# A change to a kernel

A Trainium2 kernel in raw Bass. Each change is traced through the code before it is run; then its result is given, and at the end why.

## The inputs

From the reference program:

~~~python
kernel_name = 'mk_gps_d2_gnn_r8_f89f3c'
~~~

The reference program's inputs, by name, type and shape:

~~~text
x: float32 [1250, 512]
src: int32 [21250]
dst: int32 [21250]
edge_weight: float32 [21250]
L0_gnn_Wp0: float32 [512, 512]
L0_gnn_bp0: float32 [512]
L0_gnn_Wl0: float32 [512, 512]
L0_gnn_bl0: float32 [512]
L0_gnn_Wr0: float32 [512, 512]
L0_gnn_g0: float32 [512]
L0_gnn_be0: float32 [512]
L0_gnn_Wp1: float32 [512, 512]
L0_gnn_bp1: float32 [512]
L0_gnn_Wl1: float32 [512, 512]
L0_gnn_bl1: float32 [512]
L0_gnn_Wr1: float32 [512, 512]
L0_gnn_g1: float32 [512]
L0_gnn_be1: float32 [512]
L0_gnn_Wp2: float32 [512, 512]
L0_gnn_bp2: float32 [512]
L0_gnn_Wl2: float32 [512, 512]
L0_gnn_bl2: float32 [512]
L0_gnn_Wr2: float32 [512, 512]
L0_mix_Wq: float32 [512, 512]
L0_mix_bq: float32 [512]
L0_mix_Wk: float32 [512, 512]
L0_mix_bk: float32 [512]
L0_mix_Wv: float32 [512, 512]
L0_mix_bv: float32 [512]
L0_mix_Wo: float32 [512, 512]
L0_mix_bo: float32 [512]
L0_mix_W1: float32 [512, 256]
L0_mix_b1: float32 [256]
L0_mix_W2: float32 [256, 512]
L0_mix_b2: float32 [512]
L0_mix_g1: float32 [512]
L0_mix_be1: float32 [512]
L0_mix_g2: float32 [512]
L0_mix_be2: float32 [512]
L0_ffn_Wg: float32 [512, 8]
L0_ffn_W1: float32 [8, 512, 256]
L0_ffn_b1: float32 [8, 256]
L0_ffn_W2: float32 [8, 256, 512]
L0_ffn_b2: float32 [8, 512]
L1_gnn_Wm: float32 [512, 256]
L1_gnn_bm: float32 [256]
L1_gnn_W1: float32 [512, 128]
L1_gnn_b1: float32 [128]
L1_gnn_gamma: float32 [128]
L1_gnn_beta: float32 [128]
L1_gnn_W2: float32 [128, 512]
L1_gnn_b2: float32 [512]
L1_mix_W_qkv: float32 [1536, 512]
L1_mix_W_proj: float32 [512, 512]
L1_mix_b_proj: float32 [512]
L1_ffn_Wr_sp: float32 [512, 8]
L1_ffn_br_sp: float32 [8]
L1_ffn_Wr_fq: float32 [512, 8]
L1_ffn_br_fq: float32 [8]
L1_ffn_Ws1: float32 [512, 256]
L1_ffn_bs1: float32 [256]
L1_ffn_Ws2: float32 [256, 512]
L1_ffn_bs2: float32 [512]
L1_ffn_W1_sp: float32 [8, 512, 256]
L1_ffn_b1_sp: float32 [8, 256]
L1_ffn_W2_sp: float32 [8, 256, 512]
L1_ffn_b2_sp: float32 [8, 512]
L1_ffn_W1_fq: float32 [8, 512, 256]
L1_ffn_b1_fq: float32 [8, 256]
L1_ffn_W2_fq: float32 [8, 256, 512]
L1_ffn_b2_fq: float32 [8, 512]
~~~

## The kernel

This version passes the check below. Parts that the changes do not touch are left out, as marked.

~~~python
from contextlib import ExitStack
import numpy as np
import concourse.bass as bass
from concourse import mybir
ALU = mybir.AluOpType
ACT = mybir.ActivationFunctionType
F32 = mybir.dt.float32
F32R = mybir.dt.float32r
BF16 = mybir.dt.bfloat16
I32 = mybir.dt.int32
I16 = mybir.dt.int16
X_AXIS = mybir.AxisListType.X
N = 1250
D = 512
TP = 125
NT = N // TP
KC = D // 128
CH = [(0, 500), (500, 500), (1000, 250)]
# ... lines 19 to 27 left out
HEADS = 8
# ... lines 29 to 32 left out
EPS = 1e-6
# ... lines 34 to 39 left out
AT_XX = AT_RAW + UNIT
# ... lines 41 to 51 left out
ROWS = ["bk", "bv", "bo", "mg1", "mbe1", "mb2", "mg2", "mbe2", "bp0", "bl0", "g0", "be0",
        "bp1", "bl1", "g1", "be1", "bp2", "bl2", "gnnA", "gnnB", "gnnb2", "bproj", "bs2"]
NROW = 5
COLS = {"bq": 0, "mb1": 4, "fb1": 6, "bs1": 6 + 2 * E0}
NCOL = 8 + 2 * E0
E = 8
ST = 128
# ... lines 59 to 64 stand in the diff
        self.free = 0
        self.a = 0
        self.d = 0
        self.stage = 0
        self.seq = 0
        self.unit = 0
# ... lines 71 to 74 left out
def program(nc, A, out):
    ctx = ExitStack()
    with ctx:
        def sb(name, shape, dt=F32):
            return ctx.enter_context(nc.sbuf_tensor(name, shape, dt))
        def sem(name):
            return ctx.enter_context(nc.semaphore(name))
# ... lines 82 to 86 left out
        ps = ctx.enter_context(nc.psum_tensor("ps", [128, 8, 512], F32))
# ... lines 88 to 97 left out
        XH = f32r_at("XH", AT_XX, [128, KC, N])
        XL = f32r_at("XL", AT_XX + KC * N, [128, KC, N])
        HH = f32r_at("HH", AT_XX + 2 * KC * N, [128, 2, N])
        HL = f32r_at("HL", AT_XX + 2 * KC * N + 2 * N, [128, 2, N])
# ... lines 102 to 106 left out
        V = sb("V", [128, 4, 512])
        rows = sb("rows", [128, NROW, D])
        BC = sb("BC", [128, 2, N])
# ... lines 110 to 113 left out
        ident = sb("ident", [128, 128])
        ones2 = sb("ones", [128, 2])
        ones = ones2[:, 0:1].to_broadcast([128, 128])
        mask_h = sb("mask_h", [128, KC, HEADS])
        mask_p = sb("mask_p", [128, 128])
        small = sb("small", [128, SMALL])
        R1t = R1[0:TP, :].rearrange("p (t d) -> p t d", t=NT)
        R2t = R2[0:TP, :].rearrange("p (t d) -> p t d", t=NT)
# ... lines 122 to 125 left out
        A2t = A2[0:TP, :].rearrange("p (t d) -> p t d", t=NT)
        A1c = A1[:, 0:KC * N].rearrange("p (k n) -> p k n", k=KC)
        A2c = A2[:, 0:KC * N].rearrange("p (k n) -> p k n", k=KC)
        Q0c = at(AT_Q, KC * N).rearrange("p (k n) -> p k n", k=KC)
        X0t = at(AT_XX, NT * D)[0:TP, :].rearrange("p (t d) -> p t d", t=NT)
# ... lines 131 to 143 left out
        rinv = sm(NT)
        valid = sm(NT)
        kvb = BC[:, 0, 0:512].rearrange("p (c e) -> p c e", c=KC)
        blkA = sm(KC * HEADS)
        blkB = sm(KC * HEADS)
        ksc = sm(KC)
        qsc = sm(KC)
        acc12 = sm(12)
        acc12b = sm(12)
        LG0 = _at[0]
        s80 = [sm(80) for _ in range(5)]
# ... lines 155 to 157 left out
        mtop = sm(80)
        gate = sm(20)
        epsc = sm(1)
# ... lines 161 to 166 left out
        MfA = A3[0:TP, :].rearrange("p (t d) -> p t d", t=NT)
        MfB = R1[0:TP, 0:NT * 256].rearrange("p (t d) -> p t d", t=NT)
# ... lines 169 to 198 left out
        slotf = bc(2 * NT)
        sloti = bc(2 * NT).bitcast(I32)
        wk = bc(160)
        backi = bc(6).bitcast(I32)
# ... lines 203 to 208 stand in the diff
        wst = [R2[0:TP, NT * 128 * i:NT * 128 * (i + 1)].rearrange("p (t e) -> p t e", t=NT) for i in range(2)]
        wtst = [R2[:, NT * 128 * (2 + i):NT * 128 * (2 + i) + N] for i in range(2)]
        _g = [AT_XX]
        def gr(k, p=128):
# ... lines 213 to 253 left out
        psum_full = sem("psum_full")
        psum_free = sem("psum_free")
        act_out = sem("act_out")
        dve_out = sem("dve_out")
        act_seq = sem("act_seq")
        dve_seq = sem("dve_seq")
# ... lines 260 to 269 left out
        oh_ready = sem("oh_ready")
        oh_used = sem("oh_used")
        bounds_ready = sem("bounds_ready")
        blk_full = sem("blk_full")
# ... lines 274 to 279 stand in the diff
        route_consts = sem("route_consts")
        onehot_ready = sem("onehot_ready")
        slot_ready = sem("slot_ready")
        tile_experts = sem("tile_experts")
# ... lines 284 to 306 left out
        def bank(j):
            return ps[:, j % 8, :]
        def end_stage(eng, n, k=3):
            n.stage += 1
            eng.drain().then_inc(stage_done, 1)
            eng.wait_ge(stage_done, 3 * n.stage)
        def row(name, w=D, o=0):
            return rows[0:TP, ROW_SLOT[name], o:o + w]
        def heads_dot(pe, n, qT, blk, eps):
# ... lines 316 to 329 left out
        def rows_attn(pe, n, qT):
            for t in range(NT):
                j = n.full
                pe.wait_ge(psum_free, j - 7)
                for c in range(KC):
                    last = pe.matmul(bank(j)[0:TP, 128 * c:128 * c + 128], lhsT=qT[:, c, TP * t:TP * t + TP],
                                     rhs=kvb[:, c, :], start=True, stop=True, skip_group_check=True)
                last.then_inc(psum_full, 1)
                n.full += 1
        def weighted_sums(pe, n, which):
            j = n.full
            pe.wait_ge(psum_free, j - 7)
            for c in range(KC):
                for t in range(NT):
                    last = pe.matmul(bank(j)[:, 8 * c:8 * c + 8], lhsT=R1t[:, t, 128 * c:128 * c + 128],
                                     rhs=s80[which][0:TP, 8 * t:8 * t + 8], start=t == 0, stop=t == NT - 1,
                                     skip_group_check=True)
            last.then_inc(psum_full, 1)
            n.full += 1
        def gate_logits(pe, n, o, w):
            j = n.full
            pe.wait_ge(psum_free, j - 7)
            for t in range(NT):
                s = slice(TP * t, TP * t + TP)
                mms = []
                for k in range(KC):
                    mms += [(XH[:, k, s], wgH[:, k, o:o + w]), (XH[:, k, s], wgL[:, k, o:o + w]),
                            (XL[:, k, s], wgH[:, k, o:o + w])]
                for i, (l, r) in enumerate(mms):
                    last = pe.matmul(bank(j)[0:TP, w * t:w * t + w], lhsT=l, rhs=r, start=i == 0,
# ... lines 360 to 365 stand in the diff
                    for i in range(4)]
        def graph_pe(pe, n):
            pe.wait_ge(bounds_ready, 1)
            pe.transpose(ps[0:128, 0, 0:TP], dstf[:, 0:128], ident[0:TP, 0:TP])
            pe.transpose(ps[0:NCH - 128, 1, 0:TP], dstf[:, 128:NCH], ident[0:TP, 0:TP]).then_inc(turn_full, 1)
            pe.wait_ge(bounds_ready, 2)
            pe.transpose(ps[0:2 * NB, 2, 0:128], bnd_v[:, 0, :, :].rearrange("p b two -> p (b two)"), ident[:, :])
            pe.transpose(ps[0:2 * NB, 2, 128:NCH],
                         bnd_v[0:NCH - 128, 1, :, :].rearrange("p b two -> p (b two)"),
                         ident[0:NCH - 128, 0:NCH - 128]).then_inc(turn_full, 1)
            pe.wait_ge(bounds_ready, 3)
            pe.transpose(ps[0:1, 3, 0:2 * NB], bnd_c[0:2 * NB, 0:1], ident[0:2 * NB, 0:2 * NB]).then_inc(turn_full, 1)
# ... lines 378 to 391 left out
            for b in range(NB):
# ... lines 393 to 397 left out
                def visits(c, start):
                    for i in range(VIS):
                        pe.wait_ge(oh_ready, pe.snap(chunks) + 1)
                        for t in range(NT):
                            last = pe.matmul(ps[:, 3 * (b % 2) + t // 4, 128 * (t % 4):128 * (t % 4) + 128],
# ... lines 403 to 405 left out
                                             skip_group_check=True)
# ... lines 407 to 694 left out
        def _(pe):
            n = Counts()
            def job(mms):
                j = n.full
                if j >= 8:
                    pe.wait_ge(psum_free, j - 7)
                last = None
                for i, (o, l, r) in enumerate(mms):
                    last = pe.matmul(o, lhsT=l, rhs=r, start=(i == 0), stop=(i == len(mms) - 1),
                                     skip_group_check=True)
                last.then_inc(psum_full, 1)
                n.full += 1
            def unit():
                u = n.unit
                pe.wait_ge(w_ready, u + 1)
                return wH[u % 2], wL[u % 2]
            def unit_done():
                n.unit += 1
                pe.drain().then_inc(w_used, 1)
            def gemm_cols(XHs, XLs, K, WHv, WLv, M, ready=None):
                for (c0, w) in CH:
                    for m in range(M):
                        o = bank(n.full)[:, 0:w]
                        mms = []
                        for k in range(K):
                            a, b = WHv[:, k, 128 * m:128 * m + 128], WLv[:, k, 128 * m:128 * m + 128]
                            mms += [(o, a, XHs[:, k, c0:c0 + w]), (o, b, XHs[:, k, c0:c0 + w]),
                                    (o, a, XLs[:, k, c0:c0 + w])]
                        job(mms)
# ... lines 724 to 734 left out
            def v4(w):
                return w.rearrange("p (k n) -> p k n", k=KC)
# ... lines 737 to 746 left out
            def turn_back(srcT):
                for t in range(NT):
                    j = n.full
                    if j >= 8:
                        pe.wait_ge(psum_free, j - 7)
                    for k in range(KC):
                        last = pe.transpose(bank(j)[0:TP, 128 * k:128 * k + 128],
                                            srcT[:, k, TP * t:TP * t + TP], ident[:, :])
                    last.then_inc(psum_full, 1)
                    n.full += 1
            def end():
                end_stage(pe, n)
            def normed(k=1):
                n.d += k
            def x_to_cols(src):
                turn(src)
                end()
# ... lines 764 to 820 left out
            for l in range(3):
                for _ in range(2):
                    H_, L_ = unit()
# ... lines 824 to 831 left out
                H_, L_ = unit()
# ... lines 833 to 857 left out
            pe.matmul(bank(n.full)[:, :], lhsT=lgs2[0:E0, :], rhs=b2f[0:E0, :], start=True, stop=True,
                      skip_group_check=True).then_inc(psum_full, 1)
            n.full += 1
            end()
            def expert(steps=1):
                d0 = n.d
                H_, L_ = unit()
                gemm_cols(XH, XL, KC, H_[:, 0:1024].rearrange("p (k n) -> p k n", k=KC),
                          L_[:, 0:1024].rearrange("p (k n) -> p k n", k=KC), 2)
                hidden_ready = lambda t: pe.wait_ge(dve_out, d0 + 2 * steps * (1 + min(t // 4, 2)))
                gemm_rows(HH, HL, 2, H_[:, 1024:2048].rearrange("p (k n) -> p k n", k=2),
                          L_[:, 1024:2048].rearrange("p (k n) -> p k n", k=2), D, hidden_ready)
                unit_done()
                n.d += 6 * steps
            for e in range(E0):
                expert(2)
            end()
# ... lines 875 to 936 stand in the diff
                    s = i
                    pe.wait_ge(slab_loaded[s], 16 * (half + 1))
                    for m in range(2):
                        slab = slab_of(s)
                        src = MfA if half == 0 else MfB
                        job([(bank(n.full)[:, 0:w], src[:, t, 128 * m:128 * m + 128], slab[:, t, 0:w])
                             for t in range(NT)])
            end()
            H_, L_ = unit()
# ... lines 946 to 982 left out
            H_, L_ = unit()
# ... lines 984 to 1092 left out
        def _(act):
            n = Counts()
            def end():
                if n.rows:
                    act.wait_ge(rows_loaded, 16 * n.rows)
                end_stage(act, n)
# ... lines 1099 to 1106 left out
            def copies(k, dst, func=ACT.Copy):
                for i in range(k):
                    j = n.full + i
                    act.wait_ge(psum_full, j + 1)
                    o, src = dst(i, bank(j))
                    act.activation(o, src, func).then_inc(psum_free, 1)
                n.full += k
                n.free += k
            def split_cols(K=KC, XHd=None):
                XHd = XH if XHd is None else XHd
                for t in range(NT):
                    act.wait_ge(psum_full, n.full + t + 1)
                    act.activation(XHd[:, 0:K, TP * t:TP * t + TP],
                                   bank(n.full + t)[:, 0:TP * K].rearrange("p (k e) -> p k e", k=K), ACT.Copy)\
                       .then_inc(act_out, 1)
                n.full += NT
                n.free += NT
                n.a += NT
# ... lines 1125 to 1130 left out
            def skip(full, a=0, d=0):
                n.full += full
                n.free += full
                n.a += a
                n.d += d
# ... lines 1136 to 1233 left out
            act.wait_ge(dve_out, n.d + 1)
            act.activation(pr[0:TP, 0:80], lg[0:TP, 0:80], ACT.Exp).then_inc(act_out, 1)
# ... lines 1236 to 1241 left out
            for e in range(E0):
                i = 0
                for (c0, w) in CH:
                    for m in range(2):
                        bias = cols[:, COLS["fb1"] + 2 * e + m:COLS["fb1"] + 2 * e + m + 1]
                        act.wait_ge(psum_free, n.free + i + 1)
                        for s in range(2):
                            v = V[:, 2 * (i % 2) + s, 0:w]
                            act.activation(v, v, ACT.Gelu, bias=bias).then_inc(act_out, 1)
                        act.wait_ge(dve_out, n.d + 2 * i + 1)
                        act.activation(HH[:, m, c0:c0 + w], V[:, 2 * (i % 2), 0:w], ACT.Copy).then_inc(act_out, 1)
# ... lines 1253 to 1256 left out
            norm()
            def load_slab(i):
                half, (c0, w) = i // 3, CH[i % 3]
                act.dma_start(slab_of(i % 3)[:, :, 0:w],
# ... lines 1261 to 1313 stand in the diff
                for m in range(2):
                    q = 2 * i + m
                    if half == 0:
                        act.wait_ge(psum_free, n.free + q + 1)
                        src = V[:, q % 4, 0:w]
# ... lines 1319 to 1321 left out
                    act.activation(XH[:, 2 * half + m, c0:c0 + w], src, ACT.Copy).then_inc(act_out, 1)
# ... lines 1323 to 1345 left out
            for (c0, w) in CH:
                for m in range(2):
                    if i == 1:
                        act.wait_ge(dve_out, n.d + 1)
                        act.activation(pr[0:TP, :], lg[0:TP, :], ACT.Exp).then_inc(act_out, 1)
                    act.wait_ge(pa_full, i + 1)
                    if i >= 4:
                        act.wait_ge(dve_out, n.d + 1 + i - 3)
                    act.activation(V[:, i % 4, 0:w], ps[:, i % 4, 0:w], ACT.Gelu,
                                   bias=cols[:, base + m:base + m + 1]).then_inc(pa_free, 1)
# ... lines 1356 to 1383 left out
        def _(dve):
            n = Counts()
            def end():
                end_stage(dve, n)
            def own(ins):
                ins.then_inc(dve_seq, 1)
                n.seq += 1
            def settle():
                dve.wait_ge(dve_seq, n.seq)
            def skip(full, a=0, d=0):
                n.full += full
                n.free += full
                n.a += a
                n.d += d
            def split_cols(K=KC, Hd=None, Ld=None):
                Hd, Ld = (XH, XL) if Hd is None else (Hd, Ld)
                for t in range(NT):
                    s = slice(TP * t, TP * t + TP)
                    dve.wait_ge(act_out, n.a + t + 1)
                    dve.tensor_tensor(Ld[:, 0:K, s],
                                      bank(n.full + t)[:, 0:TP * K].rearrange("p (k e) -> p k e", k=K),
                                      Hd[:, 0:K, s].bitcast(F32), ALU.subtract).then_inc(psum_free, 1)
                skip(NT, NT)
# ... lines 1407 to 1442 left out
            def add_rows(dst, other):
                for t in range(NT):
                    dve.wait_ge(psum_full, n.full + t + 1)
                    dve.tensor_tensor(dst(t), bank(n.full + t)[0:TP, 0:dst(t).shape[1]], other(t), ALU.add)\
                       .then_inc(psum_free, 1)
                skip(NT)
            def per_head(t, s):
                return s[0:TP, 8 * t:8 * t + 8].unsqueeze(2).to_broadcast([TP, HEADS, 64])
            def heads(ap):
                return ap.rearrange("p (h e) -> p h e", h=HEADS)
            def c8(b):
                return b.rearrange("p (c h) -> p c h", c=KC)
# ... lines 1455 to 1497 left out
                dve.tensor_tensor(R1t[:, t, :], bank(n.full + t)[0:TP, :], row("bk"), ALU.add).then_inc(psum_free, 1)
# ... lines 1499 to 1656 left out
            dve.tensor_copy(V[0:TP, 0, :], bank(n.full)[0:TP, :]).then_inc(psum_free, 1)
            dve.wait_ge(psum_free, n.free + 1)
# ... lines 1659 to 1662 left out
            for e in range(E0):
                def g_tail(i):
                    c0, w = CH[i // 2]
                    v0, v1 = V[:, 2 * (i % 2), 0:w], V[:, 2 * (i % 2) + 1, 0:w]
                    dve.wait_ge(act_out, n.a + 3 * i + 2)
                    dve.tensor_tensor(v0, v0, v1, ALU.add).then_inc(dve_out, 1)
                    dve.wait_ge(act_out, n.a + 3 * i + 3)
                    dve.tensor_tensor(HL[:, i % 2, c0:c0 + w], v0, HH[:, i % 2, c0:c0 + w].bitcast(F32), ALU.subtract)\
                       .then_inc(dve_out, 1)
                for i in range(6):
                    c0, w = CH[i // 2]
                    dve.wait_ge(dve_out, n.d + 2 * (i - 1))
# ... lines 1675 to 1682 left out
                add_rows(lambda t: R2t[:, t, :], lambda t: R2t[:, t, :])
            dve.wait_ge(psum_free, n.free)
            end()
            norm(R2t, R1t)
# ... lines 1687 to 1777 stand in the diff
                dve.wait_ge(act_out, n.a + q + 1)
                own(dve.tensor_tensor(XL[:, q % 2, c0:c0 + w], V[:, q % 4, 0:w],
                                      XH[:, q % 2, c0:c0 + w].bitcast(F32), ALU.subtract))
            for q in range(6):
                c0, w = CH[q // 2]
# ... lines 1783 to 1788 left out
            for q in range(6, 12):
                c0, w = CH[q // 2 - 3]
                dve.wait_ge(act_out, n.a + q + 1)
                dve.tensor_tensor(XL[:, 2 + q % 2, c0:c0 + w], bank(n.full + q)[:, 0:w],
                                  XH[:, 2 + q % 2, c0:c0 + w].bitcast(F32), ALU.subtract).then_inc(psum_free, 1)
# ... lines 1794 to 1796 left out
            dve.wait_ge(psum_free, n.free)
# ... lines 1798 to 1804 left out
            for t in range(NT):
                v = V[0:TP, t % 4, :]
                dve.wait_ge(psum_full, n.full + t + 1)
                dve.tensor_tensor(v, bank(n.full + t)[0:TP, :], row("gnnb2"), ALU.add).then_inc(psum_free, 1)
                dve.wait_ge(psum_free, n.free + t + 1)
# ... lines 1810 to 1815 left out
            dve.sem_inc(head_done, 1)
# ... lines 1817 to 1986 left out
~~~

## The check

Each version is built for the chip and then run in the instruction-level simulator with its race detector on. The run must end, and the outputs must be finite and agree with the reference within bounds. A version can fail by a data race, a semaphore race, a deadlock, NaN or inf, wrong values, a read of memory that it has not written, or a refusal by the build. The simulator fills memory that was never written with NaN and refuses most reads of bytes that still belong to an earlier tile.

## Change 1, to the kernel above

~~~diff
--- before.py
+++ after.py
@@ -59,6 +59,18 @@
 NS = (N - E) // ST + E
 HEAD = 3
 SMALL = 776
+WIDE = 104
+MIX = ([("q", i) for i in range(12)] + [("head", i) for i in range(2)] + [("k", i) for i in range(12)]
+       + [("v", t) for t in range(3)] + [("shift", 0)] + [("dot", i) for i in range(3)]
+       + [("v", t) for t in range(3, 6)]
+       + [x for i in range(3) for x in [("bq", 4 * i + m) for m in range(4)] + [("v", 6 + i)]]
+       + [("bk", m) for m in range(4)] + [("v", 9), ("shift", 1)]
+       + [("source", 0)] + [("bk", 4 + m) for m in range(4)] + [("source", 1)]
+       + [("bk", 8 + m) for m in range(4)] + [("source", 2)] + [("g", t) for t in range(4)]
+       + [("shift", 2)] + [("sink", i) for i in range(3)] + [("g", t) for t in range(4, 10)]
+       + [("back", t) for t in range(10)] + [("comp", 0)] + [("bf", i) for i in range(12)] + [("kv", 0)]
+       + [("x", i) for i in range(12)] + [("p", t) for t in range(10)] + [("rinv", i) for i in range(3)])
+MJ = {name: j for j, name in enumerate(MIX)}
 class Counts:
     def __init__(self):
         self.full = 0
@@ -203,6 +215,13 @@
         mgate = bc(6)
         itok = bc(NT)
         assert _bc[0] <= N
+        blkQ = small[:, LG0:LG0 + 160].rearrange("p (c m) -> p c m", c=KC)
+        blkK = small[:, LG0 + 160:LG0 + 320].rearrange("p (c m) -> p c m", c=KC)
+        spread = [V[:, i, 0:KC * WIDE].rearrange("p (c m) -> p c m", c=KC) for i in range(2)]
+        head_of = [HL[0:WIDE, 0, 512 * i:512 * i + 512].rearrange("p (c e) -> p c e", c=KC) for i in range(2)]
+        shift = mtop[0:40, 16:19]
+        esum = mtop[32:40, 0:3]
+        etot = mtop[32:40, 3:4]
         slab_home = [at(AT_Q, NT * 500), A1[:, 0:NT * 500], A2[:, 0:NT * 500]]
         def slab_of(i):
             return slab_home[i][0:TP, :].rearrange("p (t e) -> p t e", t=NT)
@@ -274,6 +293,25 @@
         turn_full = sem("turn_full")
         turn_free = sem("turn_free")
         wst_stored = [sem(f"wst_stored{i}") for i in range(2)]
+        mx_full = sem("mx_full")
+        mx_free = [sem(f"mx_free{b}") for b in range(8)]
+        heads_spread = sem("heads_spread")
+        sums_ready = sem("sums_ready")
+        blk_ready = sem("blk_ready")
+        shift_ready = sem("shift_ready")
+        dot_ready = sem("dot_ready")
+        inv_ready = sem("inv_ready")
+        hi_ready = sem("hi_ready")
+        lo_ready = sem("lo_ready")
+        clip_ready = sem("clip_ready")
+        exp_ready = sem("exp_ready")
+        sig_ready = sem("sig_ready")
+        comp_ready = sem("comp_ready")
+        comp_rows = sem("comp_rows")
+        v_scaled = sem("v_scaled")
+        kvb_ready = sem("kvb_ready")
+        xh_ready = sem("xh_ready")
+        xl_ready = sem("xl_ready")
         zeroed = sem("zeroed")
         head_done = sem("head_done")
         bank_loaded = [sem(f"bank_loaded{g}") for g in range(2)]
@@ -360,6 +398,340 @@
                                      stop=i == len(mms) - 1, skip_group_check=True)
             last.then_inc(psum_full, 1)
             n.full += 1
+        def mx_bank(name):
+            return ps[:, MJ[name] % 8, :]
+        def mx_wait(eng, name):
+            eng.wait_ge(mx_full, MJ[name] + 1)
+            return mx_bank(name)
+        def mx_evacuated(eng, name):
+            eng.wait_ge(mx_free[MJ[name] % 8], MJ[name] // 8 + 1)
+        def mx_sem(name):
+            return mx_free[MJ[name] % 8]
+        def mix1_pe(pe, n, unit, unit_done):
+            n.mx = 0
+            def begin(name):
+                assert MIX[n.mx] == name, (MIX[n.mx], name)
+                j = n.mx
+                n.mx += 1
+                if j >= 8:
+                    pe.wait_ge(mx_free[j % 8], j // 8)
+                return ps[:, j % 8, :]
+            def cols_gemm(kind):
+                H_, L_ = unit()
+                H4, L4 = (w.rearrange("p (k n) -> p k n", k=KC) for w in (H_, L_))
+                for i in range(12):
+                    c0, w = CH[i // 4]
+                    f = slice(128 * (i % 4), 128 * (i % 4) + 128)
+                    o = begin((kind, i))[:, 0:w]
+                    for k in range(KC):
+                        pe.matmul(o, lhsT=H4[:, k, f], rhs=XH[:, k, c0:c0 + w], start=k == 0, stop=False,
+                                  skip_group_check=True)
+                        pe.matmul(o, lhsT=L4[:, k, f], rhs=XH[:, k, c0:c0 + w], start=False, stop=False,
+                                  skip_group_check=True)
+                        last = pe.matmul(o, lhsT=H4[:, k, f], rhs=XL[:, k, c0:c0 + w], start=False, stop=k == KC - 1,
+                                         skip_group_check=True)
+                    last.then_inc(mx_full, 1)
+                unit_done()
+            def rows_gemm(name, t, H4, L4, nw):
+                o = begin(name)[0:TP, 0:nw]
+                s = slice(TP * t, TP * t + TP)
+                for k in range(KC):
+                    pe.matmul(o, lhsT=XH[:, k, s], rhs=H4[:, k, 0:nw], start=k == 0, stop=False, skip_group_check=True)
+                    pe.matmul(o, lhsT=XH[:, k, s], rhs=L4[:, k, 0:nw], start=False, stop=False, skip_group_check=True)
+                    last = pe.matmul(o, lhsT=XL[:, k, s], rhs=H4[:, k, 0:nw], start=False, stop=k == KC - 1,
+                                     skip_group_check=True)
+                last.then_inc(mx_full, 1)
+            def shift_job(i, blks):
+                o = begin(("shift", i))[0:40, 0:2]
+                for blk in blks:
+                    for c in range(KC):
+                        last = pe.matmul(o, lhsT=blk[:, c, :], rhs=epsc.to_broadcast([128, 2]),
+                                         start=(blk is blks[0] and c == 0), stop=(blk is blks[-1] and c == KC - 1),
+                                         skip_group_check=True)
+                last.then_inc(mx_full, 1)
+            def dot_job(name, i, pairs):
+                c0, w = CH[i]
+                o = begin(name)[0:40, 0:w]
+                for p, (blk, xT) in enumerate(pairs):
+                    for c in range(KC):
+                        last = pe.matmul(o, lhsT=blk[:, c, :], rhs=xT[:, c, c0:c0 + w], start=(p == 0 and c == 0),
+                                         stop=(p == len(pairs) - 1 and c == KC - 1), skip_group_check=True)
+                last.then_inc(mx_full, 1)
+            def spread_job(kind, which, i):
+                c0, w = CH[i // 4]
+                pe.matmul(begin((kind, i))[:, 0:w], lhsT=head_of[which][:, i % 4, :], rhs=HH[0:WIDE, 0, c0:c0 + w],
+                          start=True, stop=True, skip_group_check=True).then_inc(mx_full, 1)
+            cols_gemm("q")
+            pe.wait_ge(heads_spread, 1)
+            for i in range(2):
+                o = begin(("head", i))
+                for c in range(KC):
+                    last = pe.transpose(o[0:WIDE, 128 * c:128 * c + 128], spread[i][:, c, :], ident[:, :])
+                last.then_inc(mx_full, 1)
+            cols_gemm("k")
+            H_, L_ = unit()
+            Hv, Lv = (w.rearrange("p (k n) -> p k n", k=KC) for w in (H_, L_))
+            for t in range(3):
+                rows_gemm(("v", t), t, Hv, Lv, D)
+            pe.wait_ge(blk_ready, 2)
+            shift_job(0, [blkQ, blkK])
+            for i in range(3):
+                dot_job(("dot", i), i, [(blkQ, A1c), (blkK, A2c)])
+            for t in range(3, 6):
+                rows_gemm(("v", t), t, Hv, Lv, D)
+            for i in range(2):
+                mx_evacuated(pe, ("head", i))
+            for i in range(3):
+                pe.wait_ge(lo_ready, i + 1)
+                for m in range(4):
+                    spread_job("bq", 0, 4 * i + m)
+                rows_gemm(("v", 6 + i), 6 + i, Hv, Lv, D)
+            for m in range(4):
+                spread_job("bk", 1, m)
+            rows_gemm(("v", 9), 9, Hv, Lv, D)
+            unit_done()
+            pe.wait_ge(blk_ready, 3)
+            shift_job(1, [blkK])
+            for i in range(3):
+                dot_job(("source", i), i, [(blkK, A2c)])
+                if i < 2:
+                    for m in range(4):
+                        spread_job("bk", 1, 4 * i + 4 + m)
+            H_, L_ = unit()
+            Hg, Lg = (w[:, 0:1024].rearrange("p (k n) -> p k n", k=KC) for w in (H_, L_))
+            for t in range(4):
+                rows_gemm(("g", t), t, Hg, Lg, 256)
+            pe.wait_ge(blk_ready, 4)
+            shift_job(2, [blkQ])
+            for i in range(3):
+                dot_job(("sink", i), i, [(blkQ, A1c)])
+            for t in range(4, NT):
+                rows_gemm(("g", t), t, Hg, Lg, 256)
+            unit_done()
+            for t in range(NT):
+                o = begin(("back", t))
+                for k in range(KC):
+                    last = pe.transpose(o[0:TP, 128 * k:128 * k + 128], A2c[:, k, TP * t:TP * t + TP], ident[:, :])
+                last.then_inc(mx_full, 1)
+            pe.wait_ge(comp_ready, 1)
+            o = begin(("comp", 0))
+            for t in range(NT):
+                last = pe.transpose(o[0:TP, 8 * t:8 * t + 8], BC[32:40, 0, TP * t:TP * t + TP], ident[32:40, 32:40])
+            last.then_inc(mx_full, 1)
+            for i in range(12):
+                if i % 4 == 0:
+                    pe.wait_ge(lo_ready, 3 + i // 4 + 1)
+                spread_job("bf", 0, i)
+            o = begin(("kv", 0))
+            for t in range(NT):
+                mx_evacuated(pe, ("back", t))
+                pe.wait_ge(v_scaled, t + 1)
+                for c in range(KC):
+                    last = pe.matmul(o[:, 128 * c:128 * c + 128], lhsT=X0t[:, t, 128 * c:128 * c + 128],
+                                     rhs=R1t[:, t, 128 * c:128 * c + 128], start=(t == 0 and c == 0), stop=t == NT - 1,
+                                     skip_group_check=True)
+            last.then_inc(mx_full, 1)
+            pe.wait_ge(kvb_ready, 1)
+            for i in range(12):
+                c0, w = CH[i // 4]
+                pe.matmul(begin(("x", i))[:, 0:w], lhsT=kvb[:, i % 4, :], rhs=A1c[:, i % 4, c0:c0 + w], start=True,
+                          stop=True, skip_group_check=True).then_inc(mx_full, 1)
+            H_, L_ = unit()
+            Hp, Lp = (w.rearrange("p (k n) -> p k n", k=KC) for w in (H_, L_))
+            for t in range(NT):
+                pe.wait_ge(xl_ready, 4 * (1 + min(t // 4, 2)))
+                rows_gemm(("p", t), t, Hp, Lp, D)
+            unit_done()
+            for i, (c0, w) in enumerate(CH):
+                o = begin(("rinv", i))
+                for t in range(c0 // TP, (c0 + w) // TP):
+                    last = pe.matmul(o[:, TP * t - c0:TP * t - c0 + TP],
+                                     lhsT=rinv[0:TP, t:t + 1].to_broadcast([TP, 128]),
+                                     rhs=ident[0:TP, 0:TP], start=True, stop=True, skip_group_check=True)
+                last.then_inc(mx_full, 1)
+            assert n.mx == len(MIX)
+        def mix1_act(act, load_slab):
+            def sigmoids(kind, dst, sums):
+                for i in range(12):
+                    c0, w = CH[i // 4]
+                    o = mx_wait(act, (kind, i))
+                    act.activation(dst[:, i % 4, c0:c0 + w], o[:, 0:w], ACT.Sigmoid, accum_out=sums[:, i:i + 1])\
+                        .then_inc(mx_sem((kind, i)), 1)
+            def copy_v(t):
+                o = mx_wait(act, ("v", t))
+                act.activation(R1t[:, t, :], o[0:TP, :], ACT.Copy).then_inc(mx_sem(("v", t)), 1)
+            def copy_g(t):
+                o = mx_wait(act, ("g", t))
+                act.activation(MfA[:, t, :], o[0:TP, 0:256], ACT.Copy).then_inc(mx_sem(("g", t)), 1)
+            sigmoids("q", A1c, acc12)
+            for i in range(2):
+                o = mx_wait(act, ("head", i))
+                act.activation(head_of[i], o[0:WIDE, :].rearrange("p (c e) -> p c e", c=KC), ACT.Copy)\
+                    .then_inc(mx_sem(("head", i)), 1)
+            sigmoids("k", A2c, acc12b)
+            act.drain().then_inc(sums_ready, 1)
+            for t in range(3):
+                copy_v(t)
+            act.wait_ge(shift_ready, 1)
+            for i, (c0, w) in enumerate(CH):
+                o = mx_wait(act, ("dot", i))
+                act.activation(BC[0:40, 0, c0:c0 + w], o[0:40, 0:w], ACT.Identity, bias=shift[0:40, 0:1])\
+                    .then_inc(mx_sem(("dot", i)), 1)
+            for i, (c0, w) in enumerate(CH):
+                act.wait_ge(inv_ready, i + 1)
+                act.activation(HH[0:40, 0, c0:c0 + w], BC[0:40, 1, c0:c0 + w], ACT.Copy).then_inc(hi_ready, 1)
+            for t in range(3, NT):
+                copy_v(t)
+            act.wait_ge(shift_ready, 2)
+            for i, (c0, w) in enumerate(CH):
+                o = mx_wait(act, ("source", i))
+                act.activation(BC[32:40, 0, c0:c0 + w], o[32:40, 0:w], ACT.Identity, bias=shift[32:40, 1:2])\
+                    .then_inc(mx_sem(("source", i)), 1)
+            for t in range(4):
+                copy_g(t)
+            for i, (c0, w) in enumerate(CH):
+                act.wait_ge(clip_ready, i + 1)
+                act.activation(BC[32:40, 0, c0:c0 + w], BC[32:40, 0, c0:c0 + w], ACT.Exp, accum_out=esum[:, i:i + 1])
+            act.drain().then_inc(exp_ready, 1)
+            act.wait_ge(shift_ready, 3)
+            for i, (c0, w) in enumerate(CH):
+                o = mx_wait(act, ("sink", i))
+                act.activation(BC[0:8, 0, c0:c0 + w], o[0:8, 0:w], ACT.Sigmoid, bias=shift[0:8, 2:3])\
+                    .then_inc(mx_sem(("sink", i)), 1)
+            for t in range(4, NT):
+                copy_g(t)
+            for i, (c0, w) in enumerate(CH):
+                act.wait_ge(inv_ready, 3 + i + 1)
+                act.activation(HH[0:8, 0, c0:c0 + w], BC[0:8, 0, c0:c0 + w], ACT.Copy).then_inc(hi_ready, 1)
+            for t in range(NT):
+                o = mx_wait(act, ("back", t))
+                act.activation(X0t[:, t, :], o[0:TP, :], ACT.Copy).then_inc(mx_sem(("back", t)), 1)
+            for i in range(12):
+                c0, w = CH[i // 4]
+                o = mx_wait(act, ("bf", i))
+                act.activation(A2c[:, i % 4, c0:c0 + w], o[:, 0:w], ACT.Copy).then_inc(mx_sem(("bf", i)), 1)
+            load_slab(0)
+            for i in range(12):
+                c0, w = CH[i // 4]
+                mx_evacuated(act, ("x", i))
+                act.activation(XH[:, i % 4, c0:c0 + w], V[:, i % 4, 0:w], ACT.Copy).then_inc(xh_ready, 1)
+            load_slab(1)
+            load_slab(2)
+            act.wait_ge(xl_ready, 12)
+            for i, (c0, w) in enumerate(CH):
+                o = mx_wait(act, ("rinv", i))
+                act.activation(BC[:, 0, c0:c0 + w], o[:, 0:w], ACT.Copy).then_inc(mx_sem(("rinv", i)), 1)
+        def mix1_dve(dve, n, own, settle, row, heads, per_head):
+            def head_block(k, sums, blk, o):
+                own(dve.tensor_tensor(ksc, sums[:, 0:4], sums[:, 4:8], ALU.add))
+                settle()
+                own(dve.tensor_tensor(ksc, ksc, sums[:, 8:12], ALU.add))
+                settle()
+                dve.scalar_tensor_tensor(blk[:, :, o:o + 8], ksc.unsqueeze(2).to_broadcast([128, KC, HEADS]), EPS,
+                                         mask_h[:, :, :], ALU.add, ALU.mult).then_inc(blk_ready, 1)
+                dve.wait_ge(blk_ready, k)
+            def shift_out(i):
+                o = mx_wait(dve, ("shift", i))
+                dve.tensor_scalar(shift[:, i:i + 1], o[0:40, 0:1], EPS, None, ALU.add).then_inc(mx_sem(("shift", i)), 1)
+                mx_evacuated(dve, ("shift", i))
+                dve.sem_inc(shift_ready, 1)
+            def weighted(kind, xT, sums):
+                for i in range(12):
+                    c0, w = CH[i // 4]
+                    o = mx_wait(dve, (kind, i))
+                    if i >= 4:
+                        mx_evacuated(dve, (kind, i - 4))
+                    dve.scalar_tensor_tensor(V[:, i % 4, 0:w], o[:, 0:w], 1.0, xT[:, i % 4, c0:c0 + w], ALU.mult, ALU.mult,
+                                             accum_out=sums[:, i:i + 1]).then_inc(mx_sem((kind, i)), 1)
+                own(dve.drain())
+                settle()
+            for i in range(2):
+                own(dve.memset(V[:, i, 0:KC * WIDE], 0.0))
+            own(dve.memset(small[:, LG0:LG0 + 320], 0.0))
+            settle()
+            own(dve.tensor_copy(HH[32:64, 0, :], V[32:64, 1, 0:1].to_broadcast([32, N])))
+            settle()
+            for i in range(2):
+                for j in range(2):
+                    o = 32 * i + 64 * j
+                    own(dve.tensor_copy(spread[i][:, :, o:o + 8], mask_h[:, :, :]))
+            settle()
+            dve.sem_inc(heads_spread, 1)
+            own(dve.tensor_tensor(R2t, R2t, row("bproj").unsqueeze(1).to_broadcast([TP, NT, D]), ALU.add))
+            settle()
+            dve.wait_ge(sums_ready, 1)
+            head_block(1, acc12b, blkQ, 0)
+            head_block(2, acc12, blkK, 32)
+            shift_out(0)
+            for i, (c0, w) in enumerate(CH):
+                mx_evacuated(dve, ("dot", i))
+                dve.reciprocal(BC[0:40, 1, c0:c0 + w], BC[0:40, 0, c0:c0 + w]).then_inc(inv_ready, 1)
+            for i, (c0, w) in enumerate(CH):
+                dve.wait_ge(hi_ready, i + 1)
+                dve.tensor_tensor(HH[64:104, 0, c0:c0 + w], BC[0:40, 1, c0:c0 + w], HH[0:40, 0, c0:c0 + w].bitcast(F32),
+                                  ALU.subtract).then_inc(lo_ready, 1)
+            weighted("bq", A1c, acc12)
+            head_block(3, acc12, blkK, 32)
+            shift_out(1)
+            weighted("bk", A2c, acc12b)
+            head_block(4, acc12b, blkQ, 0)
+            shift_out(2)
+            for i, (c0, w) in enumerate(CH):
+                mx_evacuated(dve, ("source", i))
+                dve.tensor_scalar(BC[32:40, 0, c0:c0 + w], BC[32:40, 0, c0:c0 + w], 1.0, -1.0, ALU.min, ALU.max)\
+                    .then_inc(clip_ready, 1)
+            dve.wait_ge(exp_ready, 1)
+            own(dve.tensor_reduce(etot, esum, X_AXIS, ALU.add))
+            settle()
+            own(dve.reciprocal(etot, etot))
+            settle()
+            dve.tensor_scalar(BC[32:40, 0, :], BC[32:40, 0, :], etot, float(N) / 8.0, ALU.mult, ALU.mult)\
+                .then_inc(comp_ready, 1)
+            for i, (c0, w) in enumerate(CH):
+                mx_evacuated(dve, ("sink", i))
+                dve.tensor_tensor(BC[0:8, 0, c0:c0 + w], BC[0:8, 0, c0:c0 + w], BC[0:8, 1, c0:c0 + w], ALU.mult)\
+                    .then_inc(inv_ready, 1)
+            for i, (c0, w) in enumerate(CH):
+                dve.wait_ge(hi_ready, 3 + i + 1)
+                dve.tensor_tensor(HH[64:72, 0, c0:c0 + w], BC[0:8, 0, c0:c0 + w], HH[0:8, 0, c0:c0 + w].bitcast(F32),
+                                  ALU.subtract).then_inc(lo_ready, 1)
+            o = mx_wait(dve, ("comp", 0))
+            dve.tensor_copy(s80[4][0:TP, :], o[0:TP, 0:80]).then_inc(mx_sem(("comp", 0)), 1)
+            mx_evacuated(dve, ("comp", 0))
+            for t in range(NT):
+                mx_evacuated(dve, ("v", t))
+                dve.tensor_tensor(heads(R1t[:, t, :]), heads(R1t[:, t, :]), per_head(t, s80[4]), ALU.mult)\
+                    .then_inc(v_scaled, 1)
+            o = mx_wait(dve, ("kv", 0))
+            dve.tensor_tensor(kvb, o.rearrange("p (c e) -> p c e", c=KC),
+                              mask_p[:, :].unsqueeze(1).to_broadcast([128, KC, 128]), ALU.mult).then_inc(mx_sem(("kv", 0)), 1)
+            mx_evacuated(dve, ("kv", 0))
+            dve.sem_inc(kvb_ready, 1)
+            def low_part(i):
+                c0, w = CH[i // 4]
+                dve.wait_ge(xh_ready, i + 1)
+                dve.tensor_tensor(XL[:, i % 4, c0:c0 + w], V[:, i % 4, 0:w], XH[:, i % 4, c0:c0 + w].bitcast(F32),
+                                  ALU.subtract).then_inc(xl_ready, 1)
+            for i in range(12):
+                c0, w = CH[i // 4]
+                o = mx_wait(dve, ("x", i))
+                mx_evacuated(dve, ("bf", i))
+                if i >= 4:
+                    dve.wait_ge(xl_ready, i - 3)
+                dve.tensor_tensor(V[:, i % 4, 0:w], o[:, 0:w], A2c[:, i % 4, c0:c0 + w], ALU.mult)\
+                    .then_inc(mx_sem(("x", i)), 1)
+                if i >= 1:
+                    low_part(i - 1)
+            low_part(11)
+            for t in range(NT):
+                mx_evacuated(dve, ("g", t))
+            own(dve.tensor_tensor(MfA, MfA, row("gnnA", 256).unsqueeze(1).to_broadcast([TP, NT, 256]), ALU.add))
+            settle()
+            own(dve.tensor_tensor(MfB, MfA, rinv[0:TP, :].unsqueeze(2).to_broadcast([TP, NT, 256]), ALU.mult))
+            for t in range(NT):
+                o = mx_wait(dve, ("p", t))
+                dve.tensor_tensor(R2t[:, t, :], o[0:TP, :], R2t[:, t, :], ALU.add).then_inc(mx_sem(("p", t)), 1)
+            settle()
         def load_bounds(eng, regs, g):
             eng.reg_load(regs, bnd_i[0:1, 8 * g:8 * g + 8])
             return [(eng.snap(regs[2 * i], min_val=0, max_val=NCH - 2 * VIS), eng.snap(regs[2 * i + 1], min_val=2 * VIS, max_val=NCH))
@@ -875,62 +1247,7 @@
             normed()
             end()
             x_to_cols(lambda t: R1t[:, t, :])
-            for _ in range(2):
-                H_, L_ = unit()
-                gemm_cols(XH, XL, KC, v4(H_), v4(L_), KC)
-                unit_done()
-            end()
-            heads_dot(pe, n, A1c, blkA, 1)
-            heads_dot(pe, n, A2c, blkB, 1)
-            end()
-            turn_back(A1c)
-            end()
-            weighted_sums(pe, n, 0)
-            end()
-            turn_back(A2c)
-            end()
-            weighted_sums(pe, n, 1)
-            end()
-            heads_dot(pe, n, A1c, blkA, 1)
-            heads_dot(pe, n, A2c, blkB, 1)
-            normed(2)
-            end()
-            job([(bank(n.full)[:, 0:80], ones[0:TP, :], s80[4][0:TP, :])])
-            end()
-            H_, L_ = unit()
-            gemm_rows(XH, XL, KC, v4(H_), v4(L_), D)
-            unit_done()
-            H_, L_ = unit()
-            gemm_rows(XH, XL, KC, H_[:, 0:1024].rearrange("p (k n) -> p k n", k=KC),
-                      L_[:, 0:1024].rearrange("p (k n) -> p k n", k=KC), 256)
-            unit_done()
-            end()
-            j = n.full
-            pe.wait_ge(psum_free, j - 7)
-            for c in range(KC):
-                for t in range(NT):
-                    last = pe.matmul(bank(j)[:, 128 * c:128 * c + 128], lhsT=R1t[:, t, 128 * c:128 * c + 128],
-                                     rhs=A2t[:, t, 128 * c:128 * c + 128], start=t == 0, stop=t == NT - 1,
-                                     skip_group_check=True)
-            last.then_inc(psum_full, 1)
-            n.full += 1
-            end()
-            rows_attn(pe, n, A1c)
-            end()
-            x_to_cols(lambda t: R1t[:, t, :])
-            H_, L_ = unit()
-            gemm_rows(XH, XL, KC, v4(H_), v4(L_), D)
-            unit_done()
-            end()
-            for (c0, w) in CH:
-                j = n.full
-                pe.wait_ge(psum_free, j - 7)
-                for t in range(c0 // TP, (c0 + w) // TP):
-                    last = pe.matmul(bank(j)[:, TP * t - c0:TP * t - c0 + TP],
-                                     lhsT=rinv[0:TP, t:t + 1].to_broadcast([TP, 128]),
-                                     rhs=ident[0:TP, 0:TP], start=True, stop=True, skip_group_check=True)
-                last.then_inc(psum_full, 1)
-                n.full += 1
+            mix1_pe(pe, n, unit, unit_done)
             end()
             for half in range(2):
                 for i, (c0, w) in enumerate(CH):
@@ -1261,53 +1578,11 @@
                               d_wt[0:N, c0:c0 + w].rearrange("(t p) e -> p t e", p=TP) if half == 0
                               else d_w[:, :, c0:c0 + w].rearrange("t p e -> p t e"))\
                    .then_inc(slab_loaded[i % 3], 16)
-            load_slab(0)
             load_rows("gnnA", "gnnB", "gnnb2", "bproj")
             end()
             split_cols()
             end()
-            for (dst, sums) in ((A1c, acc12), (A2c, acc12b)):
-                i = 0
-                for (c0, w) in CH:
-                    for m in range(KC):
-                        act.wait_ge(psum_full, n.full + i + 1)
-                        act.activation(dst[:, m, c0:c0 + w], bank(n.full + i)[:, 0:w], ACT.Sigmoid,
-                                       accum_out=sums[:, 4 * (i // 4) + m:4 * (i // 4) + m + 1]).then_inc(psum_free, 1)
-                        i += 1
-                skip(12)
-            act.wait_ge(psum_free, n.free)
-            end()
-            skip(2)
-            end()
-            copies(NT, lambda t, b: (R1t[:, t, :], b[0:TP, :]))
-            end()
-            skip(1)
-            end()
-            copies(NT, lambda t, b: (R1t[:, t, :], b[0:TP, :]))
-            end()
-            skip(1)
-            end()
-            act.wait_ge(dve_out, n.d + 1)
-            act.activation(s80[2][0:TP, :], s80[2][0:TP, :], ACT.Sigmoid).then_inc(act_out, 1)
-            act.wait_ge(dve_out, n.d + 2)
-            act.activation(s80[4][0:TP, :], s80[4][0:TP, :], ACT.Exp).then_inc(act_out, 1)
-            skip(2, 2, 2)
-            end()
-            skip(1)
-            end()
-            skip(2 * NT)
-            end()
-            skip(1)
-            end()
-            load_slab(2)
-            skip(NT)
-            end()
-            load_slab(1)
-            split_cols()
-            end()
-            skip(NT)
-            end()
-            copies(3, lambda i, b: (BC[:, 0, CH[i][0]:CH[i][0] + CH[i][1]], b[:, 0:CH[i][1]]))
+            mix1_act(act, load_slab)
             end()
             for i in range(6):
                 half, (c0, w) = i // 3, CH[i % 3]
@@ -1687,91 +1962,7 @@
             end()
             split_cols()
             end()
-            skip(24)
-            dve.wait_ge(psum_free, n.free)
-            for (sums, col, blk) in ((acc12, qsc, blkB), (acc12b, ksc, blkA)):
-                own(dve.tensor_tensor(col, sums[:, 0:4], sums[:, 4:8], ALU.add))
-                settle()
-                own(dve.tensor_tensor(col, col, sums[:, 8:12], ALU.add))
-                settle()
-                own(dve.scalar_tensor_tensor(c8(blk), col.unsqueeze(2).to_broadcast([128, KC, HEADS]), EPS,
-                                             mask_h[:, :, :], ALU.add, ALU.mult))
-                settle()
-            end()
-            for i in range(2):
-                dve.wait_ge(psum_full, n.full + 1)
-                dve.tensor_scalar(s80[2 + i][0:TP, :], bank(n.full)[0:TP, 0:80], EPS, None, ALU.add)\
-                   .then_inc(psum_free, 1)
-                skip(1)
-                dve.wait_ge(psum_free, n.free)
-                own(dve.reciprocal(s80[i][0:TP, :], s80[2 + i][0:TP, :]))
-            settle()
-            end()
-            skip(NT)
-            end()
-            for (i, blk) in ((0, blkB), (1, blkA)):
-                dve.wait_ge(psum_full, n.full + 1)
-                dve.scalar_tensor_tensor(c8(blk), bank(n.full)[:, 0:32].rearrange("p (c h) -> p c h", c=KC), EPS,
-                                         mask_h[:, :, :], ALU.add, ALU.mult).then_inc(psum_free, 1)
-                skip(1)
-                dve.wait_ge(psum_free, n.free)
-                end()
-                if i == 0:
-                    skip(NT)
-                    end()
-            dve.wait_ge(psum_full, n.full + 1)
-            dve.tensor_scalar(s80[2][0:TP, :], bank(n.full)[0:TP, 0:80], EPS, None, ALU.add).then_inc(dve_out, 1)
-            dve.sem_inc(psum_free, 1)
-            dve.wait_ge(psum_full, n.full + 2)
-            dve.tensor_scalar(s80[4][0:TP, :], bank(n.full + 1)[0:TP, 0:80], EPS, None, ALU.add).then_inc(psum_free, 1)
-            dve.wait_ge(psum_free, n.free + 2)
-            dve.tensor_scalar(s80[4][0:TP, :], s80[4][0:TP, :], 1.0, -1.0, ALU.min, ALU.max).then_inc(dve_out, 1)
-            dve.wait_ge(act_out, n.a + 1)
-            own(dve.tensor_tensor(s80[2][0:TP, :], s80[2][0:TP, :], s80[0][0:TP, :], ALU.mult))
-            settle()
-            skip(2, 2, 2)
-            end()
-            dve.wait_ge(psum_full, n.full + 1)
-            own(dve.tensor_reduce(mtop[0:TP, 0:8], bank(n.full)[0:TP, 0:80].rearrange("p (t h) -> p h t", h=8),
-                                  X_AXIS, ALU.add))
-            settle()
-            dve.sem_inc(psum_free, 1)
-            own(dve.reciprocal(mtop[0:TP, 8:16], mtop[0:TP, 0:8]))
-            settle()
-            own(dve.scalar_tensor_tensor(s80[3][0:TP, :].rearrange("p (t h) -> p t h", h=8),
-                                         s80[4][0:TP, :].rearrange("p (t h) -> p t h", h=8), float(N) / 8.0,
-                                         mtop[0:TP, 8:16].unsqueeze(1).to_broadcast([TP, NT, 8]), ALU.mult, ALU.mult))
-            settle()
-            skip(1)
-            end()
-            for t in range(NT):
-                dve.wait_ge(psum_full, n.full + t + 1)
-                dve.tensor_tensor(heads(A2t[:, t, :]), heads(bank(n.full + t)[0:TP, :]), per_head(t, s80[3]), ALU.mult)\
-                   .then_inc(psum_free, 1)
-            skip(NT)
-            add_rows(lambda t: MfA[:, t, :], lambda t: row("gnnA", 256))
-            end()
-            dve.wait_ge(psum_full, n.full + 1)
-            dve.tensor_tensor(kvb, bank(n.full).rearrange("p (c e) -> p c e", c=KC),
-                              mask_p[:, :].unsqueeze(1).to_broadcast([128, KC, 128]), ALU.mult).then_inc(psum_free, 1)
-            skip(1)
-            end()
-            for t in range(NT):
-                dve.wait_ge(psum_full, n.full + t + 1)
-                dve.tensor_tensor(heads(R1t[:, t, :]), heads(bank(n.full + t)[0:TP, :]), per_head(t, s80[2]), ALU.mult)\
-                   .then_inc(psum_free, 1)
-            skip(NT)
-            end()
-            split_cols()
-            end()
-            own(dve.tensor_tensor(R2t, R2t, row("bproj").unsqueeze(1).to_broadcast([TP, NT, D]), ALU.add))
-            settle()
-            add_rows(lambda t: R2t[:, t, :], lambda t: R2t[:, t, :])
-            dve.wait_ge(psum_free, n.free)
-            end()
-            own(dve.tensor_tensor(MfB, MfA, rinv[0:TP, :].unsqueeze(2).to_broadcast([TP, NT, 256]), ALU.mult))
-            settle()
-            skip(3)
+            mix1_dve(dve, n, own, settle, row, heads, per_head)
             end()
             def msg_tail(q):
                 c0, w = CH[q // 2]
~~~

### Trace

1. Hunks in order.
- Constants: WIDE=104, and MIX/MJ, a list of 131 PSUM jobs; job j uses bank j%8.
- Views: blkQ/blkK over `small` at LG0..LG0+320; spread over V slots 0-1; head_of over HL; shift/esum/etot over mtop.
- Semaphores: mx_full, mx_free[8] and 18 others.
- New mix1_pe, mix1_act and mix1_dve, touching A1, A2, A3, R1, R2, BC, HH, HL, XH, XL, V and all banks.
- PE, ACT and DVE bodies: 14 stages with barriers become one call and one `end()`; load_slab moves into mix1_act.

2. Do the stage barriers and counters stay equal? The removed sequence has 14 ends on PE (with the one inside `x_to_cols`), 14 on ACT and 14 on DVE; each engine keeps one. The new code touches none of psum_full, psum_free, act_out or dve_out, and the removed `normed(2)` matches the two removed dve_out increments. Weight units are still q, k, v, g, p, five `unit()` calls in the old order. Any wait by an unprinted queue on an absolute stage number is out of view.

3. Does PE's `begin` order equal MIX? Indices: q 0-11, head 12-13, k 14-25, v0-2 26-28, shift0 29, dot 30-32, v3-5 33-35, bq0-3 36-39, v6 40, bq4-7 41-44, v7 45, bq8-11 46-49, v8 50, bk0-3 51-54, v9 55, shift1 56, source0 57, bk4-7 58-61, source1 62, bk8-11 63-66, source2 67, g0-3 68-71, shift2 72, sink 73-75, g4-9 76-81, back 82-91, comp 92, bf 93-104, kv 105, x 106-117, p 118-127, rinv 128-130. The PE code issues these, so the assert holds and the total is 131.

4. Could two increments meet one mx_free wait? Job j waits `mx_free[j % 8]` at j//8, and its evacuation makes j//8+1. Job 41 (bank 1) waits for 5, made by v3 (33). Job 49 cannot become full before job 41's increment. Increments from ACT and DVE on one bank are therefore serial, and mx_full has PE alone as its source.

5. Deadlock between three fixed orders?
- bq0 (36) waits lo_ready 1, which needs ACT's dots (already issued), DVE's reciprocals and ACT's hi copies. None needs a later PE job.
- bq4 (41) needs v3 freed; ACT does v3 just after the hi copies.
- shift1 (56) waits blk_ready 3; DVE posts it after bq11 (49), which is earlier.
- bk9 (64) needs shift1 freed and bk10 (65) needs source0 freed. DVE does shift_out(1) before bk, and ACT reaches source0 after v9.
- shift2 (72) waits blk_ready 4, after bk11 (66).
- g9 (81) needs sink0 (73). ACT passes exp once DVE clips, which needs shift2 and the sources; all are issued.
- back8 (90) needs back0, which ACT reaches after inv_ready 6. That needs only sinks and exp.
- kv (105) waits v_scaled, after comp (92).
- x8 (114) needs x0, freed by DVE; low_part needs ACT's XH copy, which follows bf and a DMA issue.
- rinv0 (128) needs p2, freed by DVE after g.
No cycle.

6. Are all 104 rows of the spread product written? `tensor_copy(HH[32:64, 0, :], V[32:64, 1, 0:1]...)` zeros 32-63, then ACT writes 0-39 and DVE writes 64-103. Rows 8-31 of dot come from zero columns of blkQ/blkK, so they hold the shift, about 1e-6, and its reciprocal is about 1e6, finite. head_of has zeros there because spread was memset over 416 columns. spread[0] is filled at 0-7 and 64-71, spread[1] at 32-39 and 96-103, matching hi and lo rows. No NaN source appears.

7. Same-engine hazards. The Trainium skill's Vector page warns that a DRAIN does not make a same-engine read after write safe without a semaphore.
- `head_block` settles between its steps and waits blk_ready.
- `weighted` ends with `own(dve.drain())` and `settle()` before acc12 is read.
- V slots are reused after `mx_evacuated(dve, (kind, i - 4))`; the x loop uses `dve.wait_ge(xl_ready, i - 3)`.
- The sink product is re-read only after hi_ready, which follows its own inv_ready.
- ACT's esum is covered by the drain carrying exp_ready.
Each pair has a wait.

8. Overlays. X0t is 5120 words, so it covers XH (5000) and 120 words of XL. Is either still read when ACT writes `X0t[:, t, :]`? mx_full of back follows every v and g matmul; matmuls complete in program order per the Trainium skill's TensorE page. XH is rewritten only after x is evacuated, hence after kv. kvb lies on BC[:, 0, 0:512], with the sink and comp data; DVE writes it after kv is full, hence after comp, hi_ready 6 and lo_ready 6. MfB lies on R1 and is written after the x jobs, hence after kv read R1t. A2c is overwritten by bf after `back` read it; bk's DVE read precedes inv_ready 4. load_slab(1) and (2) follow the evacuation of x11, so A1 and A2 are free.

9. blkQ/blkK take LG0..LG0+320, which is s80[0..3]; comp uses s80[4] at LG0+320, disjoint. blkK is rewritten after bq jobs, past dot; blkQ after bk jobs. rinv is a separate allocation.

10. BC row 1 is now written over 0:40. Could the `bc(...)` tables live there with live contents? Their base and first writers are left out, so this stays open.

11. Accumulation flags: kv has `start=(t == 0 and c == 0)`. The one start clears the bank's bits; c=1..3 at t=0 find them clear and overwrite, then t=1..9 add. The Trainium skill's PSUM page gives this idiom for disjoint columns.

12. Operand rules. DVE pairs of SBUF inputs start in one quadrant: BC[0:40] with HH[0:40], BC[0:8] with BC[0:8]. Starts are 0, 32 or 64, and the HH[32:64] slice is exactly 32 rows. PSUM appears at most once per DVE instruction. The comp transposes use BC[32:40] with ident[32:40, 32:40], both at 32. f32r operands HH and HL are written as f32r.

13. Arithmetic. Row h is q·(sum k+eps) and row 32+h is k·(sum q+eps), each plus eps·sum(blk)+EPS, as before. bq sums q/row give blkK for source; bk sums k/row give blkQ for sink. Clip, exp, division by the sum and N/8, sigmoid times inverse all match the removed code. hi plus lo keeps the inverse accurate. p waits xl_ready 4, 8, 12, covering tiles 0-3, 4-7 and 8-9.

14. No fault follows from the printed lines. The riskiest new access is X0t over XH/XL, closed by mx_full of `back` following every g matmul. What remains is the unseen owner of BC row 1. The forecast is a pass.

Verdict before the run: it passes the check (chance of passing: 77 in 100).

### Result

The version passed the check. It also gave the right result on a Trainium2 chip.

## Why change 1 passed

A near version failed with a data race:

~~~text
RaceCondition: Single-core race (core 0)
WRITE(small) without proper synchronization with prior op READ(small) which is DVE instruction #1285, but this WRITE is only synchronized with DVE instructions through #1284.
Prior Instruction I-21390 : DVE TensorScalarPtr wait:S[dve_seq]>=458 out=[dt.float32@small_set+246:[[776, 128], [40, 4], [1, 8]]] in=[dt.float32@small_set+214:[[776, 128], [1, 4], [0, 8]], 0.000001, dt.float32@mask_h_set:[[32, 128], [1, 32]]] op0=AluOpType.add reverse0=False op1=AluOpType.mult reverse1=False apply_transpose=False is_tensor_scalar_addr=False is_scalar_tensor_tensor=True is_tensor_tensor_scan=False negate_second_output=False  update:S[blk_ready]++1
[cut]
~~~

From that version to this one (the hunks that bear on the fault; 6 others are left out):

~~~diff
--- before.py
+++ after.py
@@ -623,5 +623,5 @@
                 act.activation(BC[:, 0, c0:c0 + w], o[:, 0:w], ACT.Copy).then_inc(mx_sem(("rinv", i)), 1)
         def mix1_dve(dve, n, own, settle, row, heads, per_head):
-            def head_block(sums, blk, o):
+            def head_block(k, sums, blk, o):
                 own(dve.tensor_tensor(ksc, sums[:, 0:4], sums[:, 4:8], ALU.add))
                 settle()
@@ -630,7 +630,8 @@
                 dve.scalar_tensor_tensor(blk[:, :, o:o + 8], ksc.unsqueeze(2).to_broadcast([128, KC, HEADS]), EPS,
                                          mask_h[:, :, :], ALU.add, ALU.mult).then_inc(blk_ready, 1)
+                dve.wait_ge(blk_ready, k)
             def shift_out(i):
                 o = mx_wait(dve, ("shift", i))
-                dve.tensor_scalar(shift[:, 0:1], o[0:40, 0:1], EPS, None, ALU.add).then_inc(mx_sem(("shift", i)), 1)
+                dve.tensor_scalar(shift[:, i:i + 1], o[0:40, 0:1], EPS, None, ALU.add).then_inc(mx_sem(("shift", i)), 1)
                 mx_evacuated(dve, ("shift", i))
                 dve.sem_inc(shift_ready, 1)
@@ -658,6 +661,6 @@
             settle()
             dve.wait_ge(sums_ready, 1)
-            head_block(acc12b, blkQ, 0)
-            head_block(acc12, blkK, 32)
+            head_block(1, acc12b, blkQ, 0)
+            head_block(2, acc12, blkK, 32)
             shift_out(0)
             for i, (c0, w) in enumerate(CH):
~~~

The easiest break was scratch reuse inside DVE's own queue. `head_block` is called twice in a row, and each call starts by writing `ksc`, which the last instruction of the call before still reads through `ksc.unsqueeze(2)`. The line `dve.wait_ge(blk_ready, k)` closes it: `blk_ready` is raised only by these four instructions, so k = 1 to 4 names each completion.

The near version lacked that wait. The message's prior read is the `scalar_tensor_tensor` whose input starts at small+214, `ksc`, and whose output starts at small+246. Four words of `ksc`, four of `qsc` and twelve each of `acc12` and `acc12b` put LG0 at 246, so the output is `blkQ` with o = 0. The writer's line is cut; it is likely the first `tensor_tensor` of `head_block(acc12, blkK, 32)`, because the only other `blkQ` call is the last and no `head_block` follows it. The writer had waited through #1284 and the reader is #1285.

The deciding rule comes from the message: DVE queue order alone does not order a write after an earlier DVE read. The Trainium skill's Vector page measures the read-after-write form only. The near version on a chip: not run.

The trace in hindsight. The forecast was right. Step 7 decided it: it names that `head_block` "waits blk_ready". Step 1 is false at "mx_full, mx_free[8] and 18 others": besides those two names the diff adds 17. Step 7 never tested the reuse of `shift`; `shift[:, i:i + 1]` gives each of the three jobs its own column. Step 10 left the owner of BC row 1 open on left-out lines; the pass shows no conflict there in the simulator, and the chip run gave the right result. Step 13's "as before" rests on the left-out body of `heads_dot`.

To carry over. When barriers between stages are removed and a helper reuses a scratch tile on one engine, check that the last reader of that scratch in one call is waited on before the first write of the next call, also when both are on the same queue.
